# A change to a kernel

A Trainium2 kernel in raw Bass. Each change is traced through the code before it is run; then its result is given, and at the end why.

## The inputs

From the reference program:

~~~python
kernel_name = 'mk_flamingo_gated_d1_seqx_r8_f01f62'
~~~

The reference program's inputs, by name, type and shape:

~~~text
x: float32 [4, 256, 256]
fside_BxS2xS2_0: float32 [4, 256, 256]
ctx_1024: float32 [4, 256, 128]
g_xattn: float32 [1]
g_ffn: float32 [1]
L0_ffn_expert_wealth: float32 [8]
L0_ffn_conf_W: float32 [8, 256]
L0_ffn_conf_b: float32 [8]
L0_ffn_base_gate: float32 [256, 896]
L0_ffn_base_up: float32 [256, 896]
L0_ffn_base_down: float32 [896, 256]
L0_ffn_gate_A: float32 [8, 256, 64]
L0_ffn_gate_B: float32 [8, 64, 896]
L0_ffn_up_A: float32 [8, 256, 64]
L0_ffn_up_B: float32 [8, 64, 896]
L0_ffn_down_A: float32 [8, 896, 64]
L0_ffn_down_B: float32 [8, 64, 256]
~~~

## The kernel

This version passes the check below. Parts that the changes do not touch are left out, as marked.

~~~python
from contextlib import ExitStack
import concourse.bass as bass
from concourse import mybir
ALU = mybir.AluOpType
ACT = mybir.ActivationFunctionType
F32 = mybir.dt.float32
F32R = mybir.dt.float32r
I32 = mybir.dt.int32
U32 = mybir.dt.uint32
BF16 = mybir.dt.bfloat16
AX_X = mybir.AxisListType.X
P = 128
# ... lines 13 to 17 left out
GE = 2
def pair_tiles(pairs, groups):
    return (pairs + groups * (P - 1)) // P
def products_of(m):
    def split_product(outs, hi, lo, whi, wlo, first, last):
        n = len(outs)
        for i in range(n):
            m.matmul(outs[i], hi, whi[i], start=first, stop=False, skip_group_check=True)
        for i in range(n):
            m.matmul(outs[i], hi, wlo[i], start=False, stop=False, skip_group_check=True)
        for i in range(n):
            ins = m.matmul(outs[i], lo, whi[i], start=False, stop=last, skip_group_check=True)
        return ins
    return split_product
def build(nc, x, fside, ctxw, g_xattn, g_ffn, wealth, conf_W, conf_b,
          base_gate, base_up, base_down, gate_A, gate_B, up_A, up_B, down_A, down_B, xn, gun, yg, out):
    NB, S, H = x.shape
    I2 = ctxw.shape[2]
    E, _, R = gate_A.shape
    I = base_gate.shape[1]
    ER = E * R
    SCALING = 16.0 / 64.0
    TB = S // P
    NT = NB * TB
    HC, EC, IC = H // P, ER // P, I // P
    IH = I // 2
# ... lines 44 to 53 left out
    with stack:
        def sem(name):
            return stack.enter_context(nc.semaphore(name))
# ... lines 57 to 61 left out
        ident = sb("ident", [P, P])
# ... lines 63 to 89 left out
        Wbase_lo = sb("Wbase_lo", [P, 2, HC, I], F32R, base_scope)
        part1 = ExitStack()
        with part1:
# ... lines 93 to 114 left out
            mv2 = s1("mv2", [P, NT, 3])
            spread2 = s1("spread2", [P, NT])
            rstd2 = s1("rstd2", [P, NT])
            cW = s1("cW", [E, H])
            cWT_hi = s1("cWT_hi", [P, HC, E], F32R)
            cWT_lo = s1("cWT_lo", [P, HC, E], F32R)
# ... lines 121 to 123 left out
            bids = s1("bids", [P, NT, E])
            pick = s1("pick", [P, K, NT, E])
# ... lines 126 to 147 left out
            best = s1("best", [P, 2, NT])
            tiebreak = s1("tiebreak", [P, E])
            dif = s1("dif", [P, NT])
            linear = ExitStack()
            with linear:
                qT = sb("qT", [P, NB, 2, HC, S], BF16, linear)
            linear = ExitStack()
            with linear:
                sb("plan_pad", [P, H], F32, linear)
# ... lines 157 to 161 left out
            sb("qT_rows", [P, NB, 2, HC, S], BF16, part1)
            x2T_hi = s1("x2T_hi", [P, NB, HC, S], F32R)
            x2T_lo = s1("x2T_lo", [P, NB, HC, S], F32R)
            brow = s1("brow", [P, 2, 2, I])
        part2 = ExitStack()
        with part2:
            def s2(name, shape, dt=F32):
                return sb(name, shape, dt, part2)
            xin = s2("xin", [P, H])
            xT_hi = s2("xT_hi", [P, HC, P], F32R)
            xT_lo = s2("xT_lo", [P, HC, P], F32R)
# ... lines 173 to 184 stand in the diff
            yb = s2("yb", [P, H])
        base_scope.close()
        bin_scope = ExitStack()
        with bin_scope:
            bin_ = sb("bin", [P, 2, 2, I], F32, bin_scope)
        part3 = ExitStack()
        with part3:
            yr = sb("yr", [P, K, NT, H], F32, part3)
# ... lines 193 to 196 left out
        with psum:
            pG = ps("pG", [P, 2, 512], F32, psum)
            pU = ps("pU", [P, 2, 512], F32, psum)
            pT = ps("pT", [P, 2, 512], F32, psum)
            pY = ps("pY", [P, 512], F32, psum)
            pX = ps("pX", [P, 512], F32, psum)
# ... lines 203 to 218 left out
        s_bg, s_bu, s_bgc, s_buc = sem("s_bg"), sem("s_bu"), sem("s_bgc"), sem("s_buc")
        d_bn = [sem("d_bn0"), sem("d_bn1")]
# ... lines 221 to 225 left out
        s_before, s_onesb, s_iota = sem("s_before"), sem("s_onesb"), sem("s_iota")
        s_before0 = sem("s_before0")
        s_pickb, s_rank, s_atrow, s_attrib, s_sorted, s_plan = (sem("s_pickb"), sem("s_rank"), sem("s_atrow"), sem("s_attrib"),
                                                               sem("s_sorted"), sem("s_plan"))
        s_dest = sem("s_dest")
# ... lines 231 to 237 stand in the diff
        s_hT, s_hhi, s_hlo = sem("s_hT"), sem("s_hhi"), sem("s_hlo")
        s_Wd = sem("s_Wd")
        s_down, s_zc, s_zT, s_zhi, s_zlo, s_y, s_yc = (sem("s_down"), sem("s_zc"), sem("s_zT"), sem("s_zhi"), sem("s_zlo"),
                                                       sem("s_y"), sem("s_yc"))
        d_rows = [[sem(f"d_rows{b}_{k}") for k in range(K)] for b in range(NB)]
# ... lines 243 to 247 left out
        def add(moves, hi, lo, width):
            chunks.append((moves, hi, lo, width))
        def add_rows(source, hi, lo):
            for i in range(2):
                cols = slice(i * IH, (i + 1) * IH)
                add([(view(len(chunks))[:, 0:IH], source[:, cols])], hi[:, cols], lo[:, cols], IH)
        for gu, w in enumerate((base_gate, base_up)):
            for c in range(HC):
                add_rows(w[c * P:(c + 1) * P, :], Wbase_hi[:, gu, c, :], Wbase_lo[:, gu, c, :])
        for c in range(HC):
            for gu, w in enumerate((gate_A, up_A)):
                add([(view(len(chunks)).rearrange("p (e r) -> p e r", e=E), w[:, c * P:(c + 1) * P, :].rearrange("e h r -> h e r"))],
                    WA_hi[:, c, gu].rearrange("p g r -> p (g r)"), WA_lo[:, c, gu].rearrange("p g r -> p (g r)"), ER)
        CH_A = len(chunks)
        for c in range(IC):
            add([(view(len(chunks)).rearrange("p (e r) -> p e r", e=E), down_A[:, c * P:(c + 1) * P, :].rearrange("e i r -> i e r"))],
                WdA_hi[:, c].rearrange("p g r -> p (g r)"), WdA_lo[:, c].rearrange("p g r -> p (g r)"), ER)
        CH_DA = len(chunks)
        for g in range(0, G, 2):
            add([(view(len(chunks)).rearrange("p (g h) -> p g h", g=2), down_B[GE * g:GE * (g + 2)].rearrange("(g a) r h -> (a r) g h", a=GE))],
                WdB_hi[:, g:g + 2, :].rearrange("p g h -> p (g h)"), WdB_lo[:, g:g + 2, :].rearrange("p g h -> p (g h)"), 2 * H)
        for g in range(G):
            add_rows(gate_B[GE * g:GE * (g + 1)].rearrange("e r i -> (e r) i"), WBg_hi[:, g, :], WBg_lo[:, g, :])
        CH_U = len(chunks)
        for g in range(G):
            add_rows(up_B[GE * g:GE * (g + 1)].rearrange("e r i -> (e r) i"), WBu_hi[:, g, :], WBu_lo[:, g, :])
        CH_B = len(chunks)
        CH_1 = len(chunks)
        for c0 in range(0, IC, 2):
            c1 = min(c0 + 2, IC)
            w = (c1 - c0) * H
            add([(view(len(chunks))[:, 0:w].rearrange("p (c h) -> p c h", h=H),
                  base_down[c0 * P:c1 * P, :].rearrange("(c p) h -> p c h", p=P))],
                Wd_hi[:, c0:c1, 0:H], Wd_lo[:, c0:c1, 0:H], w)
        NCH = len(chunks)
        landed = []
        for n in range(NCH):
            landed.append((landed[n - RING] if n >= RING else 0) + 16 * len(chunks[n][0]))
        FIRST, SECOND = NT, 3 * NT
        assert NG == 2 * NT and NT * P & (NT * P - 1) == 0
        def results(b, k):
            g0 = (k * NT + TB * b) * P
            return yg[g0:g0 + TB * P, :].rearrange("(t p) h -> p t h", p=P)
        def base_bank(t, gu):
            return pU if t >= TB and gu else pG
        def alpha(b):
            return A[2 * b]
        def beta(b):
            return A[2 * b + 1]
        def dequantised(b):
            return q1[:, 2:4, b, :]
        def row_scales(b):
# ... lines 300 to 325 left out
        def _(pool):
            g = nc.gpsimd
            g.memset(ident[:, :], 0.0).then_inc(s_zero, 1)
            g.memset(ones[:, :], 1.0).then_inc(s_ones, 1)
            pool.wait_ge(s_zero, 1)
            g.affine_select(out=ident[:, :], in_=ident[:, :], compare_op=ALU.not_equal, fill=1.0, base=0,
                            pattern=[[-1, P]], channel_multiplier=1).then_inc(s_ident, 1)
            pool.wait_ge(s_ident, 1)
            g.tensor_copy(identb[:, :], ident[:, :]).then_inc(s_identb, 1)
# ... lines 335 to 353 left out
            def split_lo(n):
                _, hi, lo, width = chunks[n]
                src = raw[:, n % RING, 0:width]
                if n >= CH_1:
                    src = src.rearrange("p (c h) -> p c h", h=H)
                pool.wait_ge(s_whi, n + 1)
                g.tensor_tensor(lo, src, hi, ALU.subtract).then_inc(s_wlo, 1)
            lo_done = [0]
            def lo(count):
                for _ in range(count):
                    split_lo(lo_done[0])
                    lo_done[0] += 1
# ... lines 366 to 373 left out
            def roots1(b):
                pool.wait_ge(s_ratio, b + 1)
                g.tensor_tensor(s_rs[:, b], tmp8[:, b, :].unsqueeze(1).to_broadcast([P, 2, HC]), half[:, :, :], ALU.pow).then_inc(s_srs, 1)
            def gated(b):
                pool.wait_ge(s_sg, b + 1)
                hq = dequantised(b)
                g.tensor_tensor(q2[:, b, 0:2, :], hq[:, :, 0:I2], hq[:, :, I2:2 * I2], ALU.mult).then_inc(s_a, 1)
# ... lines 381 to 386 left out
            lo(3)
            roots1(0)
            lo(1)
            deviations1(2)
            roots1(1)
            lo(5)
# ... lines 393 to 395 left out
            lo(1)
            roots2(0)
            lo(1)
            gated(1)
            roots1(3)
            lo(1)
            roots2(1)
            lo(4)
            gated(2)
            deviations2(0)
            lo(1)
            roots2(2)
            lo(1)
            gated(3)
            deviations2(1)
            lo(1)
            roots2(3)
            lo(4)
            deviations2(2)
            lo(1)
            deviations2(3)
            lo(CH_U - lo_done[0])
            def gather(j):
                if j:
                    pool.wait_ge(s_xT, j)
                g.indirect_dma_start(out=xin[:, :], out_offset=None, in_=xn,
# ... lines 422 to 430 stand in the diff
                    pool.wait_ge(s_dest, 1)
                pool.wait_ge(s_yc, j + 1)
                g.indirect_dma_start(out=yg, out_offset=bass.IndirectOffsetOnAxis(ap=dest[:, j:j + 1], axis=0),
                                     in_=yb[:, :], in_offset=None).then_inc(d_y, 16)
# ... lines 435 to 451 stand in the diff
                    gather(j)
                    gather_base(j)
                scatter(j - 3)
            for b in range(0, NB, 2):
                pool.wait_ge(s_out1, TB * (b + 1))
                pool.wait_ge(s_second, b // 2 + 1)
                bt = slice(TB * b, TB * (b + 1))
                g.tensor_tensor(xs_all[:, bt, :], xs_all[:, bt, :], yr[:, 1, bt, :], ALU.add).then_inc(s_sum[b], 1)
        @block.scalar
        def _(act):
# ... lines 462 to 470 left out
            def split(count, end=CH_1):
                for _ in range(count):
                    if done[0] >= end:
                        break
                    n = done[0]
                    _, hi, _, width = chunks[n]
                    src = raw[:, n % RING, 0:width]
                    if n >= CH_1:
                        src = src.rearrange("p (c h) -> p c h", h=H)
                    if n == CH_U:
                        act.wait_ge(d_xn, 16 * NB)
                        act.wait_ge(s_logit, NB)
                    act.wait_ge(d_raw[n % RING], landed[n])
                    a.copy(hi, src).then_inc(s_whi, 1)
                    done[0] += 1
# ... lines 486 to 502 left out
            def scales_w(b):
                act.wait_ge(s_wbc, b + 1)
                a.copy(row_scales(b), beta(b)[:, 0:S]).then_inc(s_wrow, 1)
            def silu1(b):
                act.wait_ge(s_deq1, b + 1)
                hq = dequantised(b)
                a.activation(hq[:, :, 0:I2], hq[:, :, 0:I2], ACT.Silu).then_inc(s_sg, 1)
# ... lines 510 to 517 left out
            def scales_c(b):
                act.wait_ge(s_cbc, b + 1)
                a.copy(row_scales(b), alpha(b)[:, 0:S]).then_inc(s_crow, 1)
            def x2_hi(b):
                act.wait_ge(s_x2Tp, b + 1)
                a.dma_start(xn[b * S:(b + 1) * S, :].rearrange("(t p) h -> p t h", p=P), q1[:, 0:2, b, :]).then_inc(d_xn, 16)
                a.copy(x2T_hi[:, b].rearrange("p c s -> p (c s)"), alpha(b)[:, :]).then_inc(s_x2hi, 1)
# ... lines 525 to 528 left out
            def base_half(t, gu):
                made, copied = ((s_bg, s_bgc), (s_bu, s_buc))[gu]
                act.wait_ge(made, t + 1)
                if t >= 2 and gu == 0:
                    act.wait_ge(d_bn[t % 2], 16 * (t // 2))
                a.copy(brow[:, t % 2, gu].rearrange("p (a i) -> p a i", a=2), base_bank(t, gu)[:, :, 0:IH]).then_inc(copied, 1)
            def base_store(t):
                act.wait_ge(s_bgc, t + 1)
                act.wait_ge(s_buc, t + 1)
                a.dma_start(gun[t * P:(t + 1) * P, :], brow[:, t % 2].rearrange("p a i -> p (a i)")).then_inc(d_bn[t % 2], 16)
# ... lines 539 to 576 left out
            split(1)
            scales_w(3)
            x2_hi(0)
            split(1)
            silu1(3)
            split(2)
# ... lines 583 to 586 left out
            split(1)
# ... lines 588 to 592 left out
            split(1)
            base_half(1, 0)
            scales_c(3)
            split(1)
            base_half(1, 1)
            base_store(1)
            split(1)
# ... lines 600 to 605 left out
            split(1)
            act.wait_ge(s_logit, NB)
            a.activation(A[4][:, 0:NT * E], bids[:, :, :].rearrange("p t e -> p (t e)"), ACT.Sigmoid).then_inc(s_sig, 1)
            split(2)
            base_half(3, 0)
            split(1)
# ... lines 612 to 616 left out
            split(1)
            base_half(4, 0)
            split(2)
            base_half(4, 1)
            base_store(4)
            split(2)
            base_half(5, 0)
            split(2)
            base_half(5, 1)
# ... lines 626 to 639 stand in the diff
                src = gid[0:1, j:j + 1] if isinstance(j, int) else gid[0:1, bass.ds(j, 1)]
                return act.value_load(src, min_val=0, max_val=G - 1)
            def down_A_group(j, i, g):
                if isinstance(j, int) and j == 0:
                    act.wait_ge(s_wlo, CH_DA)
                else:
                    act.wait_ge(s_down, j)
# ... lines 647 to 653 stand in the diff
                if not first:
                    act.wait_ge(s_down, j)
                a.copy(hT_hi[:, :, :].rearrange("p c q -> p (c q)"),
                       pT[:, :, :].rearrange("p a q -> p (a q)")[:, 0:I]).then_inc(s_hhi, 1)
            def z_hi(j, first=False):
                act.wait_ge(s_zT, j + 1)
                if not first:
                    act.wait_ge(s_y, j)
                a.copy(zT_hi[:, :], pX[:, 0:P]).then_inc(s_zhi, 1)
            def tile(j, back2=True, back3=True, last=False):
                g = group(j - 1)
                h_hi(j - 1, not back2)
                if back2:
                    z_hi(j - 2, not back3)
                down_A_group(j - 1, 0, g)
                down_A_group(j - 1, 1, g)
                if not last:
                    x_hi(j + 1)
                silu(j)
                if not last:
                    xa_hi(j + 1)
            base_half(6, 0)
# ... lines 676 to 701 stand in the diff
            tile(PT - 1, last=True)
            g = group(PT - 1)
            h_hi(PT - 1)
            z_hi(PT - 2)
# ... lines 706 to 714 left out
        def _(dve):
# ... lines 716 to 722 left out
            def weights_amax(b):
                dve.wait_ge(s_wT, b + 1)
                v.tensor_reduce(amx_w[:, b, :, 0], alpha(b)[:, :].rearrange("p (c s) -> p c s", c=HC), AX_X, ALU.max,
# ... lines 726 to 735 left out
            def statistics(b, raw_, out_, wide, made):
# ... lines 737 to 744 left out
                v.tensor_reduce(wide[:, TB * b:TB * (b + 1)], mine[:, :, 1:3], AX_X, ALU.add).then_inc(made, 1)
# ... lines 746 to 751 left out
            def normal(b, moments, root, rooted, made):
                dve.wait_ge(rooted, b + 1)
                for j in range(TB):
                    t = TB * b + j
                    ins = v.tensor_scalar(q1[:, j, b, :], xs_all[:, t, :], moments[:, t, 0:1], root[:, t:t + 1], ALU.subtract, ALU.mult)
# ... lines 757 to 772 left out
            def smooth1(b):
# ... lines 774 to 776 left out
                for w in range(2):
                    qv = q1[:, 2 * w:2 * w + 2, b, :]
                    v.tensor_tensor(qv, qv, beta(b)[:, w * H:(w + 1) * H].unsqueeze(1).to_broadcast([P, 2, H]), ALU.mult).then_inc(s_smooth, 1)
# ... lines 780 to 798 left out
            def smooth2(b):
# ... lines 800 to 802 left out
                v.tensor_tensor(q2v, q2v, beta(b)[:, 0:2 * I2].rearrange("p (w q) -> p w q", w=2).unsqueeze(2).to_broadcast([P, 2, 2, I2]),
                                ALU.mult).then_inc(s_smooth2, 1)
# ... lines 805 to 811 left out
                v.tensor_scalar(sc2g[:, b, :], am[:, 0:TB], EPS, step[:, :], ALU.max, ALU.mult).then_inc(s_sc2g, 1)
# ... lines 813 to 820 left out
            def residual(b):
                dve.wait_ge(s_deq2, b + 1)
                xv_ = xs_all[:, 2 * b:2 * b + 2, :]
                v.tensor_tensor(xv_, xv_, dequantised(b), ALU.add).then_inc(s_x1, 1)
            def x2_lo(b):
                dve.wait_ge(s_x2hi, b + 1)
                v.tensor_tensor(x2T_lo[:, b].rearrange("p c s -> p (c s)"), alpha(b)[:, :],
                                x2T_hi[:, b].rearrange("p c s -> p (c s)"), ALU.subtract).then_inc(s_x2lo, 1)
            def logits_in(b):
# ... lines 830 to 832 left out
                v.tensor_tensor(bids[:, TB * b:TB * (b + 1), :], beta(b)[:, 0:TB * E].rearrange("p (t e) -> p t e", t=TB),
                                rows[:, 0, :].unsqueeze(1).to_broadcast([P, TB, E]), ALU.add).then_inc(s_logit, 1)
            def logit_weights():
# ... lines 836 to 838 left out
                v.tensor_tensor(cWT_lo[:, :, :], pc, cWT_hi[:, :, :], ALU.subtract).then_inc(s_cWT, 1)
# ... lines 840 to 916 left out
            for k in range(K):
                link(v.tensor_reduce(best[:, k, :], bid, AX_X, ALU.max))
                link(v.tensor_tensor(eq, bid, per_tile(best[:, k, :]), ALU.is_equal))
                link(v.tensor_tensor(eq, eq, tiebreak_b, ALU.mult))
                link(v.tensor_reduce(key, eq, AX_X, ALU.max))
                link(v.tensor_tensor(pick[:, k], tiebreak_b, per_tile(key), ALU.is_equal))
                if k == 0:
                    link(v.scalar_tensor_tensor(out=bid, in0=pick[:, k], scalar=-BIG, in1=bid, op0=ALU.mult, op1=ALU.add))
            pick_ = pick[:, :, :, :].rearrange("p k t (g a) -> p (k t) g a", a=GE)
            v.tensor_reduce(pickb[:, :, :], pick_, AX_X, ALU.max).then_inc(s_pickb, 1)
            v.tensor_tensor(dif[:, :], best[:, 0, :], best[:, 1, :], ALU.subtract).then_inc(s_dif, 1)
            link(v.tensor_reduce(par[:, :], pick_[:, :, :, 1], AX_X, ALU.add))
            link(v.scalar_tensor_tensor(out=code[:, :], in0=par[:, :], scalar=float(SECOND), in1=gnum[:, :], op0=ALU.mult, op1=ALU.add))
# ... lines 930 to 932 left out
            def floor_of(out_, in_, plus):
                link(v.tensor_scalar(out_, in_, 1.0 / P, plus - 0.5 + 0.5 / P, ALU.mult, ALU.add))
                link(v.tensor_scalar(out_, out_, ROUND, ROUND, ALU.add, ALU.subtract))
            floor_of(csum[:, 0, G:2 * G], A[7][:, CNT:CNT + G], 1.0 - 1.0 / P)
            for i, d in enumerate((1, 2)):
                link(v.tensor_tensor(csum[:, i + 1, G:2 * G], csum[:, i, G:2 * G], csum[:, i, G - d:2 * G - d], ALU.add))
            ends = csum[:, 2, G:2 * G]
            starts = csum[:, 2, G - 1:2 * G - 1]
            link(v.scalar_tensor_tensor(out=place[:, :, :], in0=starts.unsqueeze(1).to_broadcast([P, NG, G]), scalar=float(P),
                                        in1=A[7][:, 0:CNT].rearrange("p (g e) -> p g e", g=NG), op0=ALU.mult, op1=ALU.add))
            link(v.tensor_tensor(place[:, :, :], place[:, :, :], pickb[:, :, :], ALU.mult))
            link(v.tensor_reduce(placef[:, :], place[:, :, :], AX_X, ALU.add))
            floor_of(ptile[:, :], placef[:, :], 0.0)
            link(v.scalar_tensor_tensor(out=prow[:, :], in0=ptile[:, :], scalar=-float(P), in1=placef[:, :], op0=ALU.mult, op1=ALU.add))
# ... lines 947 to 950 left out
            v.tensor_tensor(attrib[:, :, 0, :], attile[:, :, :], code[:, :].unsqueeze(2).to_broadcast([P, NG, PT]), ALU.mult)
            v.tensor_scalar(attrib[:, :, 1, :], attile[:, :, :], frow[:, :], None, ALU.mult).then_inc(s_attrib, 1)
            link(v.tensor_tensor(past[:, :, :], fcol[0:1, 0:PT].unsqueeze(2).to_broadcast([1, PT, G]),
                                 ends[0:1].unsqueeze(1).to_broadcast([1, PT, G]), ALU.is_ge))
            link(v.tensor_reduce(gidf[:, :], past[:, :, :], AX_X, ALU.add))
# ... lines 956 to 960 left out
            link(v.scalar_tensor_tensor(out=toki[:, :], in0=codes, scalar=float(P), in1=rows_of[:, :], op0=ALU.mult, op1=ALU.add))
            v.tensor_scalar(tok[:, :], toki[:, :], NT * P - 1, None, ALU.bitwise_and).then_inc(s_plan, 1)
            dve.wait_ge(s_share, 2)
            link(v.tensor_scalar(share[:, :, :], share[:, :, :], gates[:, 1:2], None, ALU.mult))
            LIMIT = float(FIRST + SECOND) - 0.5
            v.tensor_scalar(mask[:, :, 0], codes, LIMIT, SCALING, ALU.is_lt, ALU.mult)
            v.tensor_scalar(mask[:, :, 1], codes, LIMIT, SCALING, ALU.is_gt, ALU.mult)
            v.tensor_scalar(other[:, :], codes, LIMIT, -float(P * SECOND), ALU.is_gt, ALU.mult)
            v.scalar_tensor_tensor(out=pads[:, :], in0=codes, scalar=0.5, in1=fpad[:, :], op0=ALU.is_lt, op1=ALU.mult)
            link(v.scalar_tensor_tensor(out=destf, in0=codes, scalar=float(P), in1=rows_of[:, :], op0=ALU.mult, op1=ALU.add))
            link(v.tensor_tensor(destf, destf, other[:, :], ALU.add))
            link(v.tensor_tensor(destf, destf, pads[:, :], ALU.add))
            v.tensor_scalar(dest[:, :], destf, -float(P * FIRST), None, ALU.add).then_inc(s_dest, 1)
# ... lines 974 to 981 stand in the diff
                    return m_.unsqueeze(2).to_broadcast([P, GE, R])
                return m_.unsqueeze(1).unsqueeze(3).to_broadcast([P, a, GE, R])
            def xa_mask(j, first=False):
                dve.wait_ge(s_A, j + 1)
                if not first:
                    dve.wait_ge(s_xaT, j)
                v.tensor_tensor(xa[:, :, :, :], pX[:, H:2 * H].rearrange("p (a e r) -> p a e r", a=2, e=GE), mask_of(j, 2),
                                ALU.mult).then_inc(s_xac, 1)
            def z_mask(j, first=False):
                dve.wait_ge(s_down, j + 1)
                if not first:
                    dve.wait_ge(s_zT, j)
                v.tensor_tensor(zb[:, :, :], pY[:, H:H + GR].rearrange("p (e r) -> p e r", e=GE), mask_of(j, 1),
                                ALU.mult).then_inc(s_zc, 1)
            def xa_lo(j):
                dve.wait_ge(s_xahi, j + 1)
                v.tensor_tensor(xaT_lo[:, :, :].rearrange("p a q -> p (a q)"), pX[:, H:H + 2 * P],
# ... lines 999 to 1022 stand in the diff
                v.tensor_tensor(hT_lo[:, :, :].rearrange("p c q -> p (c q)"),
                                pT[:, :, :].rearrange("p a q -> p (a q)")[:, 0:I],
                                hT_hi[:, :, :].rearrange("p c q -> p (c q)"), ALU.subtract).then_inc(s_hlo, 1)
            def z_lo(j):
                dve.wait_ge(s_zhi, j + 1)
                v.tensor_tensor(zT_lo[:, :], pX[:, 0:P], zT_hi[:, :], ALU.subtract).then_inc(s_zlo, 1)
            def y_copy(j, first=False):
                dve.wait_ge(s_y, j + 1)
                if not first:
                    dve.wait_ge(d_y, 16 * j)
                v.tensor_copy(yb[:, :], pY[:, 0:H]).then_inc(s_yc, 1)
            def tile(j, slot, back2=True, back3=True, last=False):
                if back2:
                    z_lo(j - 2)
                h_lo(j - 1)
                if back2:
                    y_copy(j - 2, not back3)
                g_add(j, slot)
                if not last:
                    x_lo(j + 1)
                u_add(j, slot)
                h_mul(j)
                if not last:
                    xa_mask(j + 1)
                    xa_lo(j + 1)
                z_mask(j - 1, not back2)
            x_lo(0)
# ... lines 1050 to 1069 stand in the diff
            with dve.Fori(4, PT - 2, 2) as j:
                tile(j, 0)
                tile(j + 1, 1)
            tile(PT - 1, (PT - 1) % 2, last=True)
            z_lo(PT - 2)
# ... lines 1075 to 1079 left out
            for b in range(NB):
                dve.wait_ge(d_rows[b][0], 16)
                for t in range(TB * b, TB * (b + 1)):
                    v.scalar_tensor_tensor(out=xs_all[:, t, :], in0=yr[:, 0, t, :], scalar=share[:, 0, t:t + 1],
                                           in1=xs_all[:, t, :], op0=ALU.mult, op1=ALU.add).then_inc(s_out1, 1)
                if b % 2:
                    dve.wait_ge(d_rows[b][1], 16)
                    for t in range(TB * b, TB * (b + 1)):
                        dve.wait_ge(s_out1, t + 1)
                        ins = v.scalar_tensor_tensor(out=xs_all[:, t, :], in0=yr[:, 1, t, :], scalar=share[:, 1, t:t + 1],
                                                     in1=xs_all[:, t, :], op0=ALU.mult, op1=ALU.add)
                    ins.then_inc(s_sum[b], 1)
        @block.tensor
        def _(pe):
# ... lines 1094 to 1096 left out
            def columns_over_rows(bank, at, columns):
                for i, column in enumerate(columns):
                    ins = m.matmul(bank[:, at + i * P:at + (i + 1) * P], column.to_broadcast([P, P]), ident[:, :], start=True, stop=True)
                return ins
            def blocks_T(bank, rows_):
                for c in range(HC):
                    for j in range(TB):
                        ins = m.transpose(bank[:, c * S + j * P:c * S + (j + 1) * P], rows_[:, j, c * P:(c + 1) * P], ident[:, :])
# ... lines 1105 to 1108 left out
            def context_T(b):
                pe.wait_ge(d_c, 16 * NB)
                for j in range(TB):
                    ins = m.transpose(beta(b)[:, j * P:(j + 1) * P], q2[:, b, 2 + j, :], ident[:, :])
# ... lines 1113 to 1117 left out
            def factors1(b):
                pe.wait_ge(s_srs, b + 1)
                pe.wait_ge(s_camax, b + 1)
                columns_over_rows(beta(b), 0, [s_rs[:, b, w, c:c + 1] for w in range(2) for c in range(HC)]).then_inc(s_bc, 1)
# ... lines 1122 to 1129 left out
            def products1(b):
                pe.wait_ge(s_qx, b + 1)
                pe.wait_ge(s_qw, b + 1)
                for j in range(TB):
                    for c in range(HC):
                        ins = m.matmul(alpha(b)[:, j * S:(j + 1) * S], qT[:, b, 0, c, j * P:(j + 1) * P], qT[:, b, 1, c, :],
                                       start=(c == 0), stop=(c == HC - 1))
# ... lines 1137 to 1141 left out
            def gated_T(b):
                pe.wait_ge(s_a, b + 1)
                pe.wait_ge(s_deq1, b + 1)
                for j in range(TB):
                    ins = m.transpose(alpha(b)[:, j * P:(j + 1) * P], q2[:, b, j, :], ident[:, :])
# ... lines 1147 to 1151 left out
            def scaled2_T(b):
                pe.wait_ge(s_t2, b + 1)
                pe.wait_ge(s_aamax, b + 1)
                for i in range(4):
                    ins = m.transpose(alpha(b)[:, i * P:(i + 1) * P], q2[:, b, i, :], ident[:, :])
                ins.then_inc(s_t2T, 1)
            def products2(b):
                pe.wait_ge(s_q2T, b + 1)
                pe.wait_ge(s_smooth2, b + 1)
                for j in range(TB):
                    ins = m.matmul(beta(b)[:, j * H:(j + 1) * H], rows_T(b)[:, 0, j * P:(j + 1) * P], rows_T(b)[:, 1, :],
# ... lines 1163 to 1172 left out
            def logit_weights_T():
                pe.wait_ge(d_small, 80)
                pe.wait_ge(s_deq2, 1)
                for c in range(HC):
                    ins = m.transpose(beta(0)[:, c * E:(c + 1) * E], cW[:, c * P:(c + 1) * P], ident[0:E, 0:E])
                ins.then_inc(s_cWTp, 1)
            split_product = products_of(m)
            def logits(b):
                pe.wait_ge(s_x2lo, b + 1)
                pe.wait_ge(s_deq2, b + 1)
                if b == 0:
                    pe.wait_ge(s_cWT, 1)
                for j in range(TB):
                    q = slice(j * P, (j + 1) * P)
                    for c in range(HC):
# ... lines 1188 to 1197 stand in the diff
                if t < TB:
                    pe.wait_ge(s_logit, 1)
                    if gu:
                        pe.wait_ge(s_bgc, t + 1)
                    elif t:
                        pe.wait_ge(s_buc, t)
                elif gu == 0:
                    if t == TB:
                        pe.wait_ge(s_buc, t)
                    pe.wait_ge(s_bgc, t)
                else:
                    if t == TB:
                        pe.wait_ge(s_logit, 2)
                    pe.wait_ge(s_buc, t)
                if t % TB == 0 and gu == 0:
                    pe.wait_ge(s_x2lo, b + 1)
                for c in range(HC):
                    if t == 0:
                        pe.wait_ge(s_wlo, 2 * (gu * HC + c + 1))
                    ins = base_product(base_bank(t, gu), gu, c, x2T_hi[:, b, c, q], x2T_lo[:, b, c, q], c == HC - 1)
# ... lines 1218 to 1309 left out
            base_half(6, 0)
            def group(j):
                src = gid[0:1, j:j + 1] if isinstance(j, int) else gid[0:1, bass.ds(j, 1)]
                return pe.value_load(src, min_val=0, max_val=G - 1)
            def x_T(j):
                pe.wait_ge(d_xin, 16 * (j + 1))
                for c in range(HC):
                    ins = m.transpose(pX[:, c * P:(c + 1) * P], xin[:, c * P:(c + 1) * P], ident[:, :])
# ... lines 1318 to 1326 stand in the diff
                pe.wait_ge(s_xac, j + 1)
# ... lines 1328 to 1347 stand in the diff
                    pe.wait_ge(s_hlo, j)
                for c in range(IC):
                    ins = m.transpose(pT[:, c // 4, (c % 4) * P:(c % 4 + 1) * P], hbuf[:, c * P:(c + 1) * P], ident[:, :])
                ins.then_inc(s_hT, 1)
            def down_products(j, chunks_, first=False):
                if chunks_[0] == 0:
                    pe.wait_ge(s_hlo, j + 1)
                    pe.wait_ge(s_Wd, 2 * (j + 1))
                    if first:
                        pe.wait_ge(s_wlo, NCH)
                    else:
                        pe.wait_ge(s_yc, j)
                        pe.wait_ge(s_zc, j)
                for c in chunks_:
                    ins = split_product([pY[:, 0:H + GR]], hT_hi[:, c, :], hT_lo[:, c, :],
                                        [Wd_hi[:, c, :]], [Wd_lo[:, c, :]], c == 0, c == IC - 1)
                if c == IC - 1:
                    ins.then_inc(s_down, 1)
            def z_T(j):
                pe.wait_ge(s_zc, j + 1)
                m.transpose(pX[:, 0:P], zb[:, :, :].rearrange("p e r -> p (e r)"), ident[:, :]).then_inc(s_zT, 1)
            def down_B_products(j, e):
# ... lines 1370 to 1429 stand in the diff
                tile(j + 1)
            tile(PT - 1, last=True)
            z_T(PT - 2)
            down_B_products(PT - 2, group(PT - 2))
            down_products(PT - 1, range(IC))
            z_T(PT - 1)
            down_B_products(PT - 1, group(PT - 1))
# ... lines 1437 to 1439 left out
def kernel(**inputs):
# ... lines 1441 to 1452 left out
    tiles = pair_tiles(pairs, inputs['L0_ffn_gate_A'].shape[0] // GE)
# ... lines 1454 to 1460 left out
~~~

## The check

Each version is built for the chip and then run in the instruction-level simulator with its race detector on. The run must end, and the outputs must be finite and agree with the reference within bounds. A version can fail by a data race, a semaphore race, a deadlock, NaN or inf, wrong values, a read of memory that it has not written, or a refusal by the build. The simulator fills memory that was never written with NaN and refuses most reads of bytes that still belong to an earlier tile. The race detector takes semaphore waits and drains, with what follows from them, as order. Queue order serves between TensorE's matmuls and transposes, except in the row-tile case below; on another engine it does not order a compute instruction's write after an earlier compute instruction's read, whatever the distance. It also counts as data races, when nothing orders them, two engines on one PSUM bank and 32-partition quadrant, reads included; two matmuls from different row tiles of one tiling mode into one bank and quadrant; and two Pool instructions in which different Q7 cores both read or both write the same 16 partitions, the cores being counted from each operand's start partition. A wait on an engine's compute instruction covers its earlier compute instructions. Most reads of SBUF or PSUM bytes last written under another tensor's name are refused, padding included.

## Change 1, to the kernel above

~~~diff
--- before.py
+++ after.py
@@ -173,12 +173,12 @@
             xa = s2("xa", [P, 2, GE, R])
             xaT_hi = s2("xaT_hi", [P, 2, P], F32R)
             xaT_lo = s2("xaT_lo", [P, 2, P], F32R)
+            hT_lo = s2("hT_lo", [P, IC, P], F32R)
+            hT_hi = s2("hT_hi", [P, IC, P], F32R)
             Wd_hi = s2("Wd_hi", [P, IC, H + GR], F32R)
             Wd_lo = s2("Wd_lo", [P, IC, H + GR], F32R)
             gb = s2("gb", [P, I])
             hbuf = s2("hbuf", [P, I])
-            hT_hi = s2("hT_hi", [P, IC, P], F32R)
-            hT_lo = s2("hT_lo", [P, IC, P], F32R)
             zb = s2("zb", [P, GE, R])
             zT_hi = s2("zT_hi", [P, P], F32R)
             zT_lo = s2("zT_lo", [P, P], F32R)
@@ -231,7 +231,7 @@
         d_xin, d_y = sem("d_xin"), sem("d_y")
         d_bin = [sem("d_bin0"), sem("d_bin1")]
         s_gadd, s_uadd = sem("s_gadd"), sem("s_uadd")
-        s_direct = sem("s_direct")
+        s_first = sem("s_first")
         s_xT, s_xhi, s_xlo = sem("s_xT"), sem("s_xhi"), sem("s_xlo")
         s_A, s_xac, s_xaT, s_xahi, s_xalo = sem("s_A"), sem("s_xac"), sem("s_xaT"), sem("s_xahi"), sem("s_xalo")
         s_g, s_u, s_silu, s_h = sem("s_g"), sem("s_u"), sem("s_silu"), sem("s_h")
@@ -422,9 +422,11 @@
                                      in_offset=bass.IndirectOffsetOnAxis(ap=tok[:, j:j + 1], axis=0)).then_inc(d_xin, 16)
             def gather_base(j):
                 if j >= 3:
-                    pool.wait_ge(s_gadd, j - 1)
-                    pool.wait_ge(s_uadd, j - 1)
-                g.indirect_dma_start(out=bin_[:, j % 2].rearrange("p a i -> p (a i)"), out_offset=None, in_=gun,
+                    pool.wait_ge(s_gadd, j - 2)
+                    pool.wait_ge(s_uadd, j - 2)
+                else:
+                    pool.wait_ge((s_u, s_g)[j % 2], 1)
+                g.indirect_dma_start(out=bin_[:, (j + 1) % 2].rearrange("p a i -> p (a i)"), out_offset=None, in_=gun,
                                      in_offset=bass.IndirectOffsetOnAxis(ap=tok[:, j:j + 1], axis=0)).then_inc(d_bin[j % 2], 16)
             def scatter(j):
                 if j == 0:
@@ -435,17 +437,17 @@
             pool.wait_ge(s_plan, 1)
             pool.wait_ge(d_xn, 16 * NB)
             gather(0)
-            lo(5)
+            lo(1)
             gather(1)
             lo(CH_1 - lo_done[0])
+            gather(2)
             pool.wait_ge(s_buc, NT)
-            for n in range(CH_1, NCH):
-                split_lo(n)
-            gather(2)
+            split_lo(CH_1)
             for i in range(2):
                 pool.wait_ge(d_bn[i], 16 * NT // 2)
-            pool.wait_ge(s_direct, 1)
             gather_base(1)
+            for n in range(CH_1 + 1, NCH):
+                split_lo(n)
             gather_base(2)
             for j in range(3, PT + 3):
                 if j < PT:
@@ -626,14 +628,15 @@
             base_store(5)
             def x_hi(j):
                 act.wait_ge(s_xT, j + 1)
-                if not (isinstance(j, int) and j == 0):
+                if not (isinstance(j, int) and j < 2):
                     act.wait_ge(s_A, j)
-                if isinstance(j, int) and j == 1:
-                    act.wait_ge(s_direct, 1)
-                a.copy(xT_hi[:, :, :].rearrange("p c q -> p (c q)"), pX[:, 0:H]).then_inc(s_xhi, 1)
+                to = hT_hi[:, 0:HC] if isinstance(j, int) and j == 0 else xT_hi
+                a.copy(to[:, :, :].rearrange("p c q -> p (c q)"), pX[:, 0:H]).then_inc(s_xhi, 1)
             def xa_hi(j, first=False):
                 act.wait_ge(s_xaT, j + 1)
-                if not first:
+                if isinstance(j, int) and j == 1:
+                    act.wait_ge(s_first, 1)
+                elif not first:
                     act.wait_ge(s_u, j)
                 a.copy(xaT_hi[:, :, :].rearrange("p a q -> p (a q)"), pX[:, H:H + 2 * P]).then_inc(s_xahi, 1)
             def group(j):
@@ -647,7 +650,13 @@
                 to, w = ((Wd_hi, WdA_hi), (Wd_lo, WdA_lo))[i]
                 a.copy(to[:, :, H:H + GR], w[:, :, bass.ds(g, 1), :].rearrange("p c a r -> p c (a r)")).then_inc(s_Wd, 1)
             def silu(j):
-                act.wait_ge(s_gadd, j + 1)
+                if isinstance(j, int) and j == 0:
+                    act.wait_ge(s_g, 1)
+                    for i in range(2):
+                        act.wait_ge(d_bn[i], 16 * NT // 2)
+                    a.activation(gb[:, :].rearrange("p (a i) -> p a i", a=2), pG[:, :, 0:IH], ACT.Silu).then_inc(s_silu, 1)
+                    return
+                act.wait_ge(s_gadd, j)
                 a.activation(gb[:, :], gb[:, :], ACT.Silu).then_inc(s_silu, 1)
             def h_hi(j, first=False):
                 act.wait_ge(s_hT, j + 1)
@@ -676,26 +685,28 @@
             act.wait_ge(s_plan, 1)
             act.wait_ge(d_xn, 16 * NB)
             x_hi(0)
-            split(CH_1)
+            split(1)
             base_half(6, 1)
             base_store(6)
+            x_hi(1)
+            split(CH_1)
             base_half(7, 0)
             xa_hi(0, first=True)
             base_half(7, 1)
             base_store(7)
             a.activation(warm[:, :], gates[:, 0:1], ACT.Silu).then_inc(s_warm, 1)
-            split(NCH - CH_1, NCH)
+            x_hi(2)
+            split(2, NCH)
+            xa_hi(1)
+            split(NCH, NCH)
+            silu(0)
             act.wait_ge(s_gid, 1)
             g = group(0)
             down_A_group(0, 0, g)
             down_A_group(0, 1, g)
-            x_hi(1)
-            silu(0)
-            xa_hi(1)
-            x_hi(2)
+            xa_hi(2)
             h_hi(0, True)
             silu(1)
-            xa_hi(2)
             tile(2, back3=False)
             with act.Fori(3, PT - 1) as j:
                 tile(j)
@@ -974,8 +985,9 @@
             dve.wait_ge(d_xn, 16 * NB)
             def x_lo(j):
                 dve.wait_ge(s_xhi, j + 1)
-                v.tensor_tensor(xT_lo[:, :, :].rearrange("p c q -> p (c q)"), pX[:, 0:H],
-                                xT_hi[:, :, :].rearrange("p c q -> p (c q)"), ALU.subtract).then_inc(s_xlo, 1)
+                hi, lo = (hT_hi[:, 0:HC], hT_lo[:, 0:HC]) if isinstance(j, int) and j == 0 else (xT_hi, xT_lo)
+                v.tensor_tensor(lo[:, :, :].rearrange("p c q -> p (c q)"), pX[:, 0:H],
+                                hi[:, :, :].rearrange("p c q -> p (c q)"), ALU.subtract).then_inc(s_xlo, 1)
             def mask_of(j, a):
                 m_ = mask[:, j, :] if isinstance(j, int) else mask[:, bass.ds(j, 1), :].rearrange("p a e -> p (a e)")
                 if a == 1:
@@ -999,24 +1011,24 @@
                                 xaT_hi[:, :, :].rearrange("p a q -> p (a q)"), ALU.subtract).then_inc(s_xalo, 1)
             def halves(ap):
                 return ap.rearrange("p (a i) -> p a i", a=2)
-            def g_add(j, slot, first=False):
+            def g_add(j, slot):
                 dve.wait_ge(s_g, j + 1)
-                if first:
-                    v.tensor_copy(halves(gb[:, :]), pG[:, :, 0:IH]).then_inc(s_gadd, 1)
-                    return
                 dve.wait_ge(d_bin[slot], 8 * j + (0, 8)[slot])
                 dve.wait_ge(s_h, j)
-                v.tensor_tensor(halves(gb[:, :]), pG[:, :, 0:IH], halves(bin_[:, slot, 0, :]), ALU.add).then_inc(s_gadd, 1)
-            def u_add(j, slot, first=False):
+                v.tensor_tensor(halves(gb[:, :]), pG[:, :, 0:IH], halves(bin_[:, 1 - slot, 0, :]), ALU.add).then_inc(s_gadd, 1)
+            def u_add(j, slot):
                 dve.wait_ge(s_u, j + 1)
-                if first:
-                    v.tensor_copy(halves(hbuf[:, :]), pU[:, :, 0:IH]).then_inc(s_uadd, 1)
-                    return
                 dve.wait_ge(s_hT, j)
-                v.tensor_tensor(halves(hbuf[:, :]), pU[:, :, 0:IH], halves(bin_[:, slot, 1, :]), ALU.add).then_inc(s_uadd, 1)
+                v.tensor_tensor(halves(hbuf[:, :]), pU[:, :, 0:IH], halves(bin_[:, 1 - slot, 1, :]), ALU.add).then_inc(s_uadd, 1)
             def h_mul(j):
                 dve.wait_ge(s_silu, j + 1)
-                dve.wait_ge(s_uadd, j + 1)
+                if isinstance(j, int) and j == 0:
+                    dve.wait_ge(s_u, 1)
+                    for i in range(2):
+                        dve.wait_ge(d_bn[i], 16 * NT // 2)
+                    v.tensor_tensor(halves(hbuf[:, :]), pU[:, :, 0:IH], halves(gb[:, :]), ALU.mult).then_inc(s_h, 1)
+                    return
+                dve.wait_ge(s_uadd, j)
                 v.tensor_tensor(hbuf[:, :], hbuf[:, :], gb[:, :], ALU.mult).then_inc(s_h, 1)
             def h_lo(j):
                 dve.wait_ge(s_hhi, j + 1)
@@ -1050,20 +1062,16 @@
             xa_mask(0, True)
             xa_lo(0)
             x_lo(1)
-            for i in range(2):
-                dve.wait_ge(d_bn[i], 16 * NT // 2)
-            g_add(0, 0, True)
             xa_mask(1)
-            u_add(0, 0, True)
             xa_lo(1)
+            x_lo(2)
+            xa_mask(2)
             h_mul(0)
             g_add(1, 1)
-            x_lo(2)
+            xa_lo(2)
+            u_add(1, 1)
             h_lo(0)
-            u_add(1, 1)
             h_mul(1)
-            xa_mask(2)
-            xa_lo(2)
             z_mask(0, True)
             tile(2, 0, back3=False)
             tile(3, 1)
@@ -1188,10 +1196,10 @@
                         ins = split_product([beta(b)[:, j * E:(j + 1) * E]], x2T_hi[:, b, c, q], x2T_lo[:, b, c, q],
                                             [cWT_hi[:, c, :]], [cWT_lo[:, c, :]], c == 0, c == HC - 1)
                 ins.then_inc(s_confT, 1)
-            def base_product(pp, gu, c, x_hi, x_lo, last):
+            def base_product(pp, gu, c, x_hi, x_lo, last, fresh=True):
                 return split_product([pp[:, i, 0:IH] for i in range(2)], x_hi, x_lo,
                                      [Wbase_hi[:, gu, c, i * IH:(i + 1) * IH] for i in range(2)],
-                                     [Wbase_lo[:, gu, c, i * IH:(i + 1) * IH] for i in range(2)], c == 0, last)
+                                     [Wbase_lo[:, gu, c, i * IH:(i + 1) * IH] for i in range(2)], fresh and c == 0, last)
             def base_half(t, gu):
                 b, q = t // TB, slice((t % TB) * P, (t % TB + 1) * P)
                 made = (s_bg, s_bu)[gu]
@@ -1318,9 +1326,10 @@
                 ins.then_inc(s_xT, 1)
             def project_A(j, e):
                 pe.wait_ge(s_xlo, j + 1)
+                x_hi, x_lo = (hT_hi, hT_lo) if isinstance(j, int) and j == 0 else (xT_hi, xT_lo)
                 for c in range(HC):
                     wsl = [w[:, c, :, bass.ds(e, 1), :].rearrange("p a g r -> p a (g r)") for w in (WA_hi, WA_lo)]
-                    ins = split_product([pX[:, H:2 * H].rearrange("p (a r) -> p a r", a=2)], xT_hi[:, c, :], xT_lo[:, c, :],
+                    ins = split_product([pX[:, H:2 * H].rearrange("p (a r) -> p a r", a=2)], x_hi[:, c, :], x_lo[:, c, :],
                                         [wsl[0]], [wsl[1]], c == 0, c == HC - 1)
                 ins.then_inc(s_A, 1)
             def xa_T(j):
@@ -1328,20 +1337,26 @@
                 for gu in range(2):
                     ins = m.transpose(pX[:, H + gu * P:H + (gu + 1) * P], xa[:, gu].rearrange("p e r -> p (e r)"), ident[:, :])
                 ins.then_inc(s_xaT, 1)
-            def expand_B(j, gu, halves_, e, first=False):
+            def expand_B(j, gu, halves_, e):
+                first = isinstance(j, int) and j == 0
                 if halves_[0] == 0:
                     if gu == 0:
                         pe.wait_ge(s_xalo, j + 1)
                     if first:
                         pe.wait_ge(s_wlo, CH_B)
+                        pe.wait_ge((s_bgc, s_buc)[gu], NT)
+                    elif isinstance(j, int) and j == 1:
+                        pe.wait_ge((s_silu, s_h)[gu], 1)
                     else:
-                        pe.wait_ge((s_gadd, s_uadd)[gu], j)
+                        pe.wait_ge((s_gadd, s_uadd)[gu], j - 1)
                 pp = (pG, pU)[gu]
                 for i in halves_:
                     wsl = [w[gu][:, bass.ds(e, 1), i * IH:(i + 1) * IH].rearrange("p a w -> p (a w)") for w in (WB_hi, WB_lo)]
-                    ins = split_product([pp[:, i, 0:IH]], xaT_hi[:, gu, :], xaT_lo[:, gu, :], [wsl[0]], [wsl[1]], not first, True)
-                if i == 1:
+                    ins = split_product([pp[:, i, 0:IH]], xaT_hi[:, gu, :], xaT_lo[:, gu, :], [wsl[0]], [wsl[1]], True, not first)
+                if i == 1 and not first:
                     ins.then_inc((s_g, s_u)[gu], 1)
+                elif i == 1 and gu == 1:
+                    ins.then_inc(s_first, 1)
             def h_T(j, first=False):
                 pe.wait_ge(s_h, j + 1)
                 if not first:
@@ -1370,60 +1385,58 @@
                 pe.wait_ge(s_zlo, j + 1)
                 wsl = [w[:, bass.ds(e, 1), :].rearrange("p a w -> p (a w)") for w in (WdB_hi, WdB_lo)]
                 split_product([pY[:, 0:H]], zT_hi[:, :], zT_lo[:, :], [wsl[0]], [wsl[1]], False, True).then_inc(s_y, 1)
-            def tile(j, back2=True, last=False):
+            def tile(j, opened=False, last=False):
                 e = group(j)
-                expand_B(j, 0, (0,), e)
-                if back2:
-                    z_T(j - 2)
-                expand_B(j, 0, (1,), e)
+                if not opened:
+                    expand_B(j, 0, (0,), e)
+                z_T(j - 2)
+                if not opened:
+                    expand_B(j, 0, (1,), e)
                 expand_B(j, 1, (0,), e)
-                if back2:
-                    down_B_products(j - 2, group(j - 2))
+                down_B_products(j - 2, group(j - 2))
                 expand_B(j, 1, (1,), e)
                 if not last:
                     x_T(j + 1)
-                down_products(j - 1, range(0, 3), not back2)
+                down_products(j - 1, range(0, 3))
                 if not last:
                     project_A(j + 1, group(j + 1))
-                down_products(j - 1, range(3, IC - 1), not back2)
+                down_products(j - 1, range(3, IC - 1))
                 if not last:
                     xa_T(j + 1)
-                down_products(j - 1, range(IC - 1, IC), not back2)
+                down_products(j - 1, range(IC - 1, IC))
                 h_T(j)
             def direct(gu):
-                pe.wait_ge((s_bgc, s_buc)[gu], NT)
                 for c in range(HC):
-                    ins = base_product((pG, pU)[gu], gu, c, xT_hi[:, c, :], xT_lo[:, c, :], False)
-                return ins
+                    ins = base_product((pG, pU)[gu], gu, c, hT_hi[:, c, :], hT_lo[:, c, :], c == HC - 1, False)
+                ins.then_inc((s_g, s_u)[gu], 1)
             x_T(0)
             base_half(6, 1)
             pe.wait_ge(s_gid, 1)
             pe.wait_ge(s_wlo, CH_A)
             project_A(0, group(0))
+            x_T(1)
             base_half(7, 0)
             xa_T(0)
             base_half(7, 1)
             pe.wait_ge(s_xalo, 1)
-            x_T(1)
+            project_A(1, group(1))
+            x_T(2)
+            e = group(0)
+            expand_B(0, 0, (0, 1), e)
+            xa_T(1)
+            expand_B(0, 1, (0, 1), e)
             direct(0)
-            direct(1).then_inc(s_direct, 1)
-            e = group(0)
-            expand_B(0, 0, (0, 1), e, first=True)
-            project_A(1, group(1))
-            expand_B(0, 1, (0, 1), e, True)
-            xa_T(1)
+            project_A(2, group(2))
+            direct(1)
+            xa_T(2)
             e = group(1)
             expand_B(1, 0, (0, 1), e)
-            x_T(2)
             expand_B(1, 1, (0, 1), e)
             h_T(0, True)
-            down_products(0, range(0, 3), True)
-            project_A(2, group(2))
-            down_products(0, range(3, IC - 1), True)
-            xa_T(2)
-            down_products(0, range(IC - 1, IC), True)
+            expand_B(2, 0, (0, 1), group(2))
+            down_products(0, range(IC), True)
             h_T(1)
-            tile(2)
+            tile(2, opened=True)
             tile(3)
             with pe.Fori(4, PT - 2, 2) as j:
                 tile(j)
~~~

### Trace

1. Hunks, in order.
 - Allocation: `hT_lo`, `hT_hi` move ahead of `Wd_hi` in part2.
 - Semaphores: `s_direct` becomes `s_first`.
 - Pool `gather_base`: bin slot `(j + 1) % 2`, thresholds `j - 2`, new waits on `s_g` or `s_u`.
 - Pool start: `gather(2)` moves earlier, one `Wd_lo` chunk comes before the `d_bn` waits and the rest after `gather_base(1)`.
 - ACT: `x_hi(0)` goes to `hT_hi`, `x_hi` waits `s_A` only from j = 2, `xa_hi(1)` waits `s_first`, `silu(0)` reads pG.
 - ACT start: `x_hi(1)` and `x_hi(2)` move earlier.
 - DVE: `x_lo(0)` goes to `hT_lo`, `g_add(0)` and `u_add(0)` are dropped, `h_mul(0)` reads pU, and the start is reordered.
 - PE: `base_product` gains `fresh`, `project_A(0)` and `direct` read hT, `expand_B(0)` opens the group, `x_T(1)`, `x_T(2)`, `xa_T` and `project_A` are reordered, `expand_B(2, 0)` precedes `tile(2, opened=True)`.

2. Shapes. `pX` is `[P, 512]` F32, which is 2 KiB per partition, one PSUM bank. `pX[:, H:2 * H]` and `pX[:, 0:H]` are its halves, with H = 256, HC = 2. aside, `xa` is transposed into 128 partitions per half, so GE * R = 128 and R = 64.

3. Allocation. The moved tensors keep part2's total, so space does not grow. With n = IC * 512 bytes, `hT_lo` starts 6 KiB into part2 and `hT_hi` follows it; both lie over part1. Do their first 1 KiB pieces overlap part1 bytes still in use? The part1 lines 93 to 114, 121 to 123, 126 to 147 and 157 to 161 are left out, so this stays undecided. The later users are plainer: `h_hi(0)` rewrites `hT_hi` after `s_hT` 1, which comes from a transpose that follows `project_A(0)` and `direct` on PE, and a wait covers the engine's earlier instructions. `h_lo(0)` waits `s_hhi` 1. That reuse is ordered.

4. gb and hbuf. Do they meet brow bytes still being stored? `silu(0)` and `h_mul(0)` both wait `d_bn` at `16 * NT // 2` = 64 for each parity, so all eight stores have ended. Closed for those two writes.

5. Bin slots. `gather_base(1)` writes slot 0 and increments `d_bin[1]`; `g_add(1, 1)` waits `d_bin[1]` at 8 + 8 = 16 and reads `1 - slot` = 0. `gather_base(2)` writes slot 1 with `d_bin[0]` 16; `g_add(2, 0)` waits 16 and reads slot 1. `gather_base(3)` rewrites slot 0 after `s_gadd` and `s_uadd` reach 1, which tile 1 now supplies because tile 0 no longer increments them. Middle trip j = 10 waits 8, tile 8's adds, the same slot. For j = 1 the bin bytes lie over the base weights: the pool waits `s_g` 1 after `direct(0)`, and for j = 2 `s_u` 1 after `direct(1)`. The counts agree.

6. Accumulation groups. `expand_B(0, gu)` starts each half with start True and leaves it open; `direct(gu)` passes `fresh=False`, so it adds, and stops at c = HC - 1. The two halves are different banks (`[P, 2, 512]`). pG was last read by ACT `base_half(7, 0)`, and `pe.wait_ge((s_bgc, s_buc)[gu], NT)` waits for it. `expand_B(1)` waits `s_silu` 1 and `s_h` 1, so pG and pU have been read. From j = 2 the wait is `s_gadd` or `s_uadd` at j - 1, matching the shifted counts. Sound.

7. Deadlock. ACT `x_hi(1)` needs `x_T(1)`, which needs `gather(1)`; that comes after `lo(1)`, fed by an ACT `split(2)` before `x_hi(0)`. `gather(2)` follows `lo` up to CH_1, fed by `split(CH_1)`. `xa_hi(1)` needs `s_first`, from `expand_B(0, 1)`, which needs `s_wlo` CH_B and `s_xalo` 1. `xa_hi(2)` waits `s_u` 2, from `expand_B(1, 1)`, which waits `s_h` 1; `h_mul(0)` precedes `xa_lo(2)` on DVE and needs only `silu(0)`, earlier on ACT. No cycle shows.

8. PE use of pX at the start. The new order is `project_A(0, group(0))`, `x_T(1)`, `base_half(7, 0)`, `xa_T(0)`. `x_T` holds one wait, `pe.wait_ge(d_xin, 16 * (j + 1))`, here 32, then transposes into `pX[:, 0:H]`. Is the old data of that half consumed? `project_A(0)` waits `s_xlo` 1, and `x_lo(0)` waited `s_xhi` 1, so the bytes are free.

9. Is the bank free as well? DVE runs `x_lo(0)` then `xa_mask(0, True)`: `dve.wait_ge(s_A, 1)`, then a read of `pX[:, H:2 * H]`. `s_A` 1 is raised by `project_A(0)`, right before `x_T(1)`. So the DVE read and the PE write both follow `project_A(0)`, on the same bank and all four quadrants. Does `d_xin` 32 imply that the mask is done? `gather(1)` follows `lo(1)` and waits `s_xT` 1; `split_lo` waits ACT's `s_whi`, whose `split(2)` comes before `x_hi(0)`. None of these depends on `s_xac`. PE's first wait on `s_xac` 1 is in `xa_T(0)`, after `x_T(1)`. Nothing orders the pair.

10. The Trainium skill (PSUM page) says a collision concerns bank and quadrant, not address: disjoint columns of one bank still collide. The check counts such a pair as a data race. Before the change, `x_T(1)` came after `pe.wait_ge(s_xalo, 1)`, which ordered it behind `xa_mask(0)`, `xa_hi(0)` and `xa_lo(0)`; that wait now stands after it.

11. Further places of the same kind. ACT `x_hi(1)` waits only `s_xT` 2 because `j < 2` skips `s_A`. It reads pX with no order against DVE `xa_mask(0)`, nor against PE `xa_T(0)`, which waits only `s_xac` 1. `x_T(2)` directly after `project_A(1)` likewise meets `xa_mask(1)`, which waits `s_A` 2. The steady loop avoids this: there `x_T(j + 1)` follows `expand_B(j, 0, (0,))` with its `s_xalo` wait.

12. Weighing. Steps 4 to 7 close; step 3 cannot be decided from the printed lines. Step 9 needs no unseen line: pX is one bank, the waits of `x_T` and `xa_mask` are printed whole, and no chain joins them, so a detector that goes by semaphore order meets it on every schedule. The forecast is a data race on the pX bank, first between PE `x_T(1)` and DVE `xa_mask(0)`, with `x_hi(1)` close behind.

Verdict before the run: it fails with a data race (chance of passing: 5 in 100).

### Result

The version failed with a data race.

~~~text
PsumBankConflict: PSUM bank conflict (core 0): PE WRITE(pX) and the earlier DVE READ(pX) both use PSUM bank 7, partitions 0-31, and nothing orders them: the earlier instruction is DVE instruction #228 and engine PE is only synchronized with DVE instructions through #227.
Prior Instruction I-1478 : DVE TensorTensor wait:S[s_A]>=1 out=[dt.float32@xa_set:[[256, 128], [1, 256]]] in=[dt.float32@pX_set+256:[[512, 128], [1, 256]], dt.float32@mask_set:[[38, 128], [0, 2], [1, 2], [0, 64]]] op=AluOpType.mult  update:S[s_xac]++1
Current Instruction I-2360 :  PE Matmult wait:S[d_xin]>=32 out=[dt.float32@pX_set:[[512, 128], [1, 128]]] in=[dt.float32@ident_set:[[128, 128], [1, 128]], dt.float32@xin_set:[[256, 128], [1, 128]]] start_tensor_calc=True stop_tensor_calc=True is_transpose=True tile_size=(128, 128) tile_position=(0, 0) 
~~~

## Trying a fix

Step 9 found this fault: PE I-2360, `x_T(1)`, waits only `d_xin` 32, while DVE I-1478, `xa_mask(0)` waiting `s_A` 1, reads pX in bank 7. Step 11 names the same slip at `x_hi(1)` and `x_T(2)`. Each `x_T` has to follow the preceding tile's `xa_T`.

~~~diff
--- before.py
+++ after.py
@@ -1415,14 +1415,14 @@
             pe.wait_ge(s_wlo, CH_A)
             project_A(0, group(0))
-            x_T(1)
             base_half(7, 0)
             xa_T(0)
+            x_T(1)
             base_half(7, 1)
             pe.wait_ge(s_xalo, 1)
             project_A(1, group(1))
-            x_T(2)
             e = group(0)
             expand_B(0, 0, (0, 1), e)
             xa_T(1)
+            x_T(2)
             expand_B(0, 1, (0, 1), e)
             direct(0)
~~~

`xa_T(j)` waits `s_xac` j + 1, so the mask precedes `x_T(j + 1)`, and `s_xT` now also covers `xa_T(j)` for `x_hi(j + 1)`. ACT then reads both halves, DVE follows through `s_xahi` and `s_xhi`, and `project_A` waits `s_xlo`. No wait is added and no cycle shows: ACT `base_half(7, 0)` and `split(CH_1)` precede `x_hi(2)`. The main risk is the moved part2 layout over unseen part1 tensors. Chance of passing: 77 in 100.

The patched version passed the check.

The run confirms that the two moves cure the pX bank race, in the simulator but not on a chip; neither move was tested alone. The cause's "Each `x_T` has to follow" is too strong: an `s_xac` wait before `x_T`, with `x_hi` held for `xa_T`, would order the pairs too. The patch gives up the overlap of `x_T(1)` with `xa_mask(0)`, but keeps `x_T(1)` before `base_half(7, 1)`. The check met no other fault in the patched version.

## Why change 1 failed

The deciding rule is bank and quadrant, not bytes. It comes from the check and the Trainium skill's PSUM page. Before the change, `pe.wait_ge(s_xalo, 1)` stood ahead of `x_T(1)` and ordered it behind `xa_mask(0)`; `x_T(2)` stood behind the `s_xalo` 2 wait in `expand_B(1, 0)`.

The result on a chip can be harmed too: by the skill page, overlapping accesses raise `PSUM_COLLISION` and mostly give the reader wrong data. Whether the two would overlap in time on a chip was not tested.

The trace in hindsight. The forecast before the first run was right. Step 9 decided it, naming the exact pair; step 10 supplied the lost wait.

Step 7 is false in saying `h_mul(0)` "needs only `silu(0)`": it also waits `s_u` 1 from `direct(1)` and `d_bn` at 64 for each parity. No cycle follows, since `direct(1)` precedes `expand_B(1, 1)` on PE.

Step 3 left the part1 overlap open, and the overlays in steps 4 and 5 rest partly on left-out allocation lines. The patched version keeps those placements and passed, so the simulator accepts them in its order of events.

Step 11's further pairs, `x_hi(1)` against `xa_mask(0)` and `xa_T(0)`, and `x_T(2)` against `xa_mask(1)`, recount as unordered in the failing version. In the patched version `x_T(1)` and `x_T(2)` follow `xa_T(0)` and `xa_T(1)`, which orders all three.

To carry over. When a transpose or matmul is issued earlier, list every other engine's access to the same PSUM bank and quadrants, other columns included, and check that semaphore waits still order each one either before or after it.
